# A change to a kernel

A Trainium2 kernel in Tile for eight cores. Each change is traced through the code before it is run; then its result is given, and at the end why.

## The inputs

From the reference program:

~~~python
kernel_name = 'mk_conv_preact_d1_conv_nchw256_r2_e9e849'
_drawn_inputs = setup_float32
def setup_float32(seed: int=0):
    np.random.seed(seed)
    _w = jnp.asarray
    def _rec_inputs():
        import jax
        import jax.numpy as jnp
        _gk = jax.random.key(0)
        x = -8.268e-05 + 0.9999 * jax.random.normal(jax.random.fold_in(_gk, 1), (4, 128, 112, 112), jnp.float32)
        return x
    x = _rec_inputs()
    def _L0_conv_setup():
        import jax, jax.numpy as jnp
        import numpy as np
        WS = 7
        HEADS = 8
        SHIFT = WS // 2
        key = jax.random.key(0)
        k1, k2, k3 = jax.random.split(key, 3)
        B, C, H, W = (4, 128, 112, 112)
        x = jax.random.normal(k1, (B, C, H, W), dtype=jnp.float32)
        w_qkv = jax.random.normal(k2, (3 * C, C), dtype=jnp.float32) * (1.0 / np.sqrt(C))
        b_qkv = jax.random.normal(k3, (3 * C,), dtype=jnp.float32) * 0.02
        return {'x': x, 'w_qkv': w_qkv, 'b_qkv': b_qkv}
    _L0_conv_all = _L0_conv_setup()
    _L0_conv_in = {k: v for k, v in _L0_conv_all.items() if k in ('w_qkv', 'b_qkv')}
    del _L0_conv_all
    return {'x': x, 'L0_conv_w_qkv': _L0_conv_in['w_qkv'], 'L0_conv_b_qkv': _L0_conv_in['b_qkv']}
def setup_float32(seed=0):
    import zlib
    import numpy as np
    out = dict(_drawn_inputs(seed))
    spreads = {}
    factors = {}
    for name, (base, spread) in spreads.items():
        noise = np.random.default_rng([zlib.crc32(name.encode()), seed]).standard_normal(out[name].shape)
        drawn = base * np.exp(spread * noise) if base else spread * noise
        out[name] = jnp.asarray(drawn.astype(out[name].dtype))
    for name, factor in factors.items():
        out[name] = (out[name] * factor).astype(out[name].dtype)
    return out
def setup_inputs():
    return {k: jnp.asarray(v).astype(jnp.bfloat16) for k, v in setup_float32(0).items()}
~~~

## The kernel

This version passes the check below.

~~~python
from concourse import mybir, bass
from concourse.libnrt import ArmIdentity, logical_to_physical_core_id
from concourse.kernels.custom_comms.operand import get_peer_info
from concourse.masks import make_identity
BF = mybir.dt.bfloat16
F32 = mybir.dt.float32
ALU = mybir.AluOpType
ACTF = mybir.ActivationFunctionType
AX = mybir.AxisListType
ET = mybir.EngineType
B, C, H, W = 4, 128, 112, 112
NSTEP = 8
BLK = 784
N_ARMS = 256
def input_shard_spec():
    return {}
def _peer_pa(arm, r):
    lg = arm.logical - arm.logical % 8 + r
    phys = logical_to_physical_core_id(lg, arm.node_id_4, trn_type="TRN2")
    return ArmIdentity(arm.node_id_4 * 128 + phys, n=N_ARMS).pa
def _mask(src, dst):
    return get_peer_info(src, dst).peer_dma_mask
def exact(tc, nc, x, b, out, cst, wk, psP, psS, ident, mask8, wps_i, bqs, nmx):
    bvc = cst.tile([128, 1], BF, name="fbv")
    nc.sync.dma_start(out=bvc[:], in_=b[256:384].rearrange("(p o) -> p o", o=1))
    for i in range(B):
        wi = wps_i[i]
        bp = psP.tile([128, 392], F32, name="fbp", tag="p")
        nc.tensor.matmul(bp[:, 0:1], wi[:, 2, :], nmx[:, i, 0, 17:18], start=True, stop=False)
        nc.tensor.matmul(bp[:, 0:1], wi[:, 2, :], nmx[:, i, 1, 17:18], start=False, stop=True)
        vb = cst.tile([128, 1], F32, name=f"fvb{i}")
        nc.vector.tensor_tensor(out=vb[:], in0=bp[:, 0:1], in1=bvc[:], op=ALU.add)
        with tc.For_i(0, 16) as wr:
            ra = nc.sync.snap(wr * 7 + 3)
            rb = nc.sync.snap((wr * 7 + 7) % 112)
            xt = wk.tile([128, BLK + 8], BF, name="fx", bufs=1)
            yt = wk.tile([128, BLK + 8], BF, name="fy", bufs=1)
            nc.sync.dma_start(out=xt[:, 0:448], in_=x[i, :, bass.ds(ra, 4), :].rearrange("c h w -> c (h w)"))
            nc.sync.dma_start(out=xt[:, 448:784], in_=x[i, :, bass.ds(rb, 3), :].rearrange("c h w -> c (h w)"))
            nc.vector.tensor_copy(out=xt[:, 784:787], in_=xt[:, 0:3])
            for j in range(16):
                xv = xt[:, 3:787].rearrange("c (r j k) -> c j r k", r=7, k=7)[:, j]
                yv = yt[:, 3:787].rearrange("c (r j k) -> c j r k", r=7, k=7)[:, j]
                xw = wk.tile([128, 49], BF, name="fxw", bufs=1)
                nc.vector.tensor_copy(out=xw[:].rearrange("c (r k) -> c r k", k=7), in_=xv)
                qp = psP.tile([128, 392], F32, name="fqp", tag="p")
                nc.tensor.matmul(qp[:, 0:49], wi[:, 0, :], xw[:], start=True, stop=True)
                nc.tensor.matmul(qp[:, 49:98], wi[:, 1, :], xw[:], start=True, stop=True)
                nc.tensor.matmul(qp[0:49, 128:256], xw[:], wi[:, 2, :], start=True, stop=True)
                qs = wk.tile([128, 49], BF, name="fqs", bufs=1)
                nc.vector.tensor_scalar(out=qs[:], in0=qp[:, 0:49], scalar1=bqs[i], scalar2=None, op0=ALU.add)
                ks = wk.tile([128, 8, 49], BF, name="fks", bufs=1)
                nc.vector.tensor_tensor(out=ks[:], in0=qp[:, 49:98].unsqueeze(1).to_broadcast([128, 8, 49]), in1=mask8[:].unsqueeze(2).to_broadcast([128, 8, 49]), op=ALU.mult)
                vs = wk.tile([49, 128], BF, name="fvs", bufs=1)
                nc.vector.tensor_copy(out=vs[:], in_=qp[0:49, 128:256])
                S = psS.tile([128, 2, 512], F32, name="S")
                nc.tensor.matmul(S[0:49, 0, 0:392], qs[:], ks[:].rearrange("c h q -> c (h q)"), start=True, stop=True)
                sv = S[0:49, 0, 0:392].rearrange("q (h k) -> q h k", k=49)
                mx = wk.tile([49, 8], F32, name="fmx", bufs=1)
                nc.vector.tensor_reduce(out=mx[:], in_=sv, axis=AX.X, op=ALU.max)
                e = wk.tile([49, 8, 49], F32, name="fe", bufs=1)
                nc.vector.tensor_tensor(out=e[:], in0=sv, in1=mx[:].unsqueeze(2).to_broadcast([49, 8, 49]), op=ALU.subtract)
                nc.scalar.activation(out=e[:], in_=e[:], func=ACTF.Exp, scale=0.25)
                sm = wk.tile([49, 8], F32, name="fsm", bufs=1)
                nc.vector.tensor_reduce(out=sm[:], in_=e[:], axis=AX.X, op=ALU.add)
                nc.vector.reciprocal(out=sm[:], in_=sm[:])
                pn = wk.tile([49, 8, 49], BF, name="fpn", bufs=1)
                nc.vector.tensor_tensor(out=pn[:], in0=e[:], in1=sm[:].unsqueeze(2).to_broadcast([49, 8, 49]), op=ALU.mult)
                tp = psP.tile([128, 8, 50], BF, name="ftp", tag="p")
                for h in range(8):
                    nc.tensor.transpose(tp[0:49, h, 0:49], pn[:, h, :], ident[0:49, 0:49])
                pt = wk.tile([49, 8, 49], BF, name="fpt", bufs=1)
                nc.vector.tensor_copy(out=pt[:], in_=tp[0:49, :, 0:49])
                op = psP.tile([128, 128], F32, name="fop", tag="p")
                for h in range(8):
                    nc.tensor.matmul(op[0:49, h * 16:h * 16 + 16], pt[:, h, :], vs[:, h * 16:h * 16 + 16], start=True, stop=True)
                on = wk.tile([49, 128], BF, name="fon", bufs=1)
                nc.vector.tensor_copy(out=on[:], in_=op[0:49, :])
                yp = psP.tile([128, 50], BF, name="fyp", tag="p")
                nc.tensor.transpose(yp[:, 0:49], on[:], ident[0:49, 0:49])
                nc.vector.scalar_tensor_tensor(out=yv, in0=yp[:, 0:49].rearrange("c (r k) -> c r k", k=7), scalar=vb[:], in1=xv, op0=ALU.add, op1=ALU.add)
            nc.vector.tensor_copy(out=yt[:, 0:3], in_=yt[:, 784:787])
            nc.sync.dma_start(out=out[i, :, bass.ds(ra, 4), :].rearrange("c h w -> c (h w)"), in_=yt[:, 0:448])
            nc.sync.dma_start(out=out[i, :, bass.ds(rb, 3), :].rearrange("c h w -> c (h w)"), in_=yt[:, 448:784])
def kernel(tc, ins, outs):
    nc = tc.nc
    x, w, b = ins["x"], ins["L0_conv_w_qkv"], ins["L0_conv_b_qkv"]
    out = outs[0]
    from contextlib import ExitStack
    with ExitStack() as es, ExitStack() as es2:
        cst = es.enter_context(tc.sbuf_pool(name="cst", bufs=1))
        wk = es.enter_context(tc.sbuf_pool(name="wk", bufs=3))
        psS = es.enter_context(tc.psum_pool(name="psS", bufs=2))
        psO = es.enter_context(tc.psum_pool(name="psO", bufs=1))
        psP = es.enter_context(tc.psum_pool(name="psP", bufs=2))
        pid = nc.sync.partition_id()
        row0 = nc.sync.snap(pid * 14)
        roww = nc.sync.snap((pid * 14 + 14) % 112)
        xs = [[cst.tile([128, BLK + 8], BF, name=f"x{i}{j}") for j in range(2)] for i in range(B)]
        for i in range(B):
            nc.sync.dma_start(out=xs[i][0][:, 0:784], in_=x[i, :, bass.ds(row0 + 3, 7), :].rearrange("c h w -> c (h w)"))
            nc.sync.dma_start(out=xs[i][1][:, 0:448], in_=x[i, :, bass.ds(row0 + 10, 4), :].rearrange("c h w -> c (h w)"))
            nc.sync.dma_start(out=xs[i][1][:, 448:784], in_=x[i, :, bass.ds(roww, 3), :].rearrange("c h w -> c (h w)"))
        imgs = [[cst.tile([128, BLK], BF, name=f"img{s}_{q}")[:] for q in range(7)] for s in range(NSTEP - 1)]
        img7 = cst.tile([128, 7, BLK + 6], BF, name="img7")
        imgs.append([img7[:, q] for q in range(7)])
        recv = [cst.tile([16 if k == 0 else 48, 128], F32, name=f"recv{k}") for k in range(2)]
        es2.enter_context(tc.manual_schedule(engines={ET.PE, ET.Activation, ET.DVE, ET.Pool}))
        wraw = cst.tile([128, 3, 128], BF, name="wraw")
        nc.scalar.dma_start(out=wraw[:], in_=w[:, :].rearrange("(a o) c -> o a c", a=3))
        bqb = cst.tile([128, 1], BF, name="bqb")
        nc.scalar.dma_start(out=bqb[:], in_=b[0:128].rearrange("(p o) -> p o", o=1))
        bvt = cst.tile([1, 128], BF, name="bvt")
        nc.scalar.dma_start(out=bvt[:], in_=b[256:384].rearrange("(o p) -> o p", o=1))
        nc.scalar.preload_act_table(ACTF.Exp)
        ident = cst.tile([128, 128], BF, name="ident")
        make_identity(nc, ident[:])
        nmx = cst.tile([128, B, 2, 32], BF, name="nmx")
        e17 = cst.tile([1, 32], BF, name="e17")
        vblf = [cst.tile([113, 1088], BF, name=f"vblk{k}") for k in range(3)]
        vblk = [t[:].rearrange("p (a b c) -> p a b c", a=8, b=4) for t in vblf]
        ksb = [cst.tile([128, 8, 2, 64], BF, name=f"ks{k}") for k in range(3)]
        onb = [[cst.tile([128, 4, 8, 16], BF, name=f"on{i}{k}") for k in range(2)] for i in range(B)]
        ys = [cst.tile([128, BLK + 8], BF, name=f"y{s}") for s in range(NSTEP)]
        rd = cst.tile([113, 16, 4, 8], F32, name="rd")
        xws = [[cst.tile([128, 16, 64], BF, name=f"xw{i}{j}") for j in range(2)] for i in range(B)]
        mhalf = cst.tile([128, 4], F32, name="mhalf")
        nc.gpsimd.memset(mhalf[:], -0.5)
        nc.gpsimd.memset(nmx[:], 0.0)
        for k in range(3):
            nc.gpsimd.memset(ksb[k][:, :, :, 49:64], 0.0)
            nc.gpsimd.memset(vblf[k][:].bitcast(F32), 0.0)
        nc.gpsimd.memset(e17[:], 0.0)
        nc.gpsimd.memset(e17[:, 17:19], 1.0)
        Ob = [psO.tile([128, 512], F32, name=f"O{u}") for u in range(2)]
        for u in range(2):
            nc.vector.memset(Ob[u][:], 1.0)
        nc.gpsimd.memset(img7[:, :, BLK:], 1.0)
        nc.gpsimd.memset(ys[NSTEP - 1][:, BLK:], 1.0)
        mm = cst.tile([113, 2, 2], F32, name="mm")
        nc.vector.memset(mm[:, 1], 1.0)
        okm = cst.tile([113, 2], F32, name="okm")
        flg = cst.tile([1, 1], mybir.dt.int32, name="flg")
        onec = cst.tile([128, 1], BF, name="onec")
        nc.gpsimd.memset(onec[:], 1.0)
        g32 = cst.tile([128, 32], F32, name="g32")
        nc.vector.tensor_reduce(out=g32[:], in_=ident[:].rearrange("p (g j) -> p g j", j=4), axis=AX.X, op=ALU.add)
        gm = cst.tile([128, 32, 4], F32, name="gm")
        nc.vector.tensor_scalar(out=gm[:], in0=g32[:].unsqueeze(2).to_broadcast([128, 32, 4]), scalar1=1.0 / 32.0, scalar2=None, op0=ALU.mult)
        sel = []
        for n in (1, 3):
            if n == 1:
                sl = cst.tile([16, 1, 1, 3], F32, name="sel1")
                nc.vector.tensor_reduce(out=sl[:, 0, 0, 0:2], in_=ident[0:16, 0:16].rearrange("p (r s) -> p s r", s=2), axis=AX.X, op=ALU.add)
                nc.vector.tensor_scalar(out=sl[:, 0, 0, 2:3], in0=sl[:, 0, 0, 0:1], scalar1=-1.0, scalar2=None, op0=ALU.mult)
                sl = sl[:].rearrange("p a b c -> p (a b c)")
            else:
                sl = cst.tile([48, 3, 3], F32, name="sel3b")
                nc.vector.tensor_reduce(out=sl[:, :, 0:2], in_=ident[0:48, 0:48].rearrange("p (r i s) -> p i s r", i=3, s=2), axis=AX.X, op=ALU.add)
                nc.vector.tensor_scalar(out=sl[:, :, 2], in0=sl[:, :, 0], scalar1=-1.0, scalar2=None, op0=ALU.mult)
                sl = sl[:].rearrange("p a b -> p (a b)")
            sel.append(sl)
        mev = cst.tile([128, 1], F32, name="mev")
        mod = cst.tile([128, 1], F32, name="mod")
        idv = ident[:].rearrange("p (h e d) -> p h e d", e=2, d=16)
        nc.vector.tensor_reduce(out=mev[:], in_=idv[:, :, 0, :], axis=AX.XY, op=ALU.add)
        nc.vector.tensor_reduce(out=mod[:], in_=idv[:, :, 1, :], axis=AX.XY, op=ALU.add)
        mask8 = cst.tile([128, 8], F32, name="mask8")
        nc.vector.tensor_reduce(out=mask8[:], in_=ident[:].rearrange("p (h d) -> p h d", d=16), axis=AX.X, op=ALU.add)
        rows2 = cst.tile([128, 1], F32, name="rows2")
        nc.vector.tensor_reduce(out=rows2[:], in_=ident[:, 113:115], axis=AX.X, op=ALU.add)
        nrow = cst.tile([128, 1], F32, name="nrow")
        nc.vector.tensor_scalar(out=nrow[:], in0=ident[:, 114:115], scalar1=-1.0, scalar2=None, op0=ALU.mult)
        identx = cst.tile([128, 98], BF, name="identx")
        nc.vector.tensor_scalar(out=identx[:].rearrange("p (a q) -> p a q", a=2), in0=ident[:].rearrange("p (a q) -> p a q", a=2)[:, :, 0:49], scalar1=rows2[:], scalar2=None, op0=ALU.add)
        for i in range(B):
            for j in range(2):
                if i < 2:
                    nc.vector.memset(xws[i][j][:, :, 49:64], 0.0)
                else:
                    nc.scalar.mul(xws[i][j][:, :, 49:64], ident[:, 0:1].unsqueeze(2).to_broadcast([128, 16, 15]), 0.0)
        def mkxw(i, j, hf, eng):
            xt, xw = xs[i][j], xws[i][j]
            cp = nc.scalar.copy if eng == "A" else nc.gpsimd.tensor_copy
            if hf == 0:
                cp(out=xt[:, 784:787], in_=xt[:, 0:3])
            v = slice(hf * 8, hf * 8 + 8)
            cp(
                out=xw[:, v, 0:49].rearrange("c j (r k) -> c j r k", k=7),
                in_=xt[:, 3:787].rearrange("c (r j k) -> c j r k", r=7, k=7)[:, v],
            )
        cc = es2.enter_context(tc.collective(
            replica_groups=[list(range(8))],
            shared_outs=[t for im in imgs[:-1] for t in im] + [img7[:]] + [t[:] for t in recv],
            sems=2 * NSTEP + 2,
        ))
        ssem, rsem = cc.sems[:2 * NSTEP], cc.sems[2 * NSTEP:]
        mine = [cst.tile([2 if k == 0 else 6, 128], F32, name=f"mine{k}") for k in range(2)]
        def bstats(i, j, st):
            for q in range(2):
                nc.vector.bn_stats(out=st[:, j * 2 + q, :], in_=xs[i][j][:, q * 392:q * 392 + 392])
        def baggr(st, mv):
            nc.vector.bn_aggr(out=mv, in_=st)
            nc.vector.scalar_tensor_tensor(out=mv[:, 1:2], in0=mv[:, 0:1], scalar=mv[:, 0:1], in1=mv[:, 1:2], op0=ALU.mult, op1=ALU.add)
        def gmat(mv, dst, n):
            gps = Ob[0][:, 272:400]
            nc.tensor.matmul(gps[0:2 * n, :], mv, gm[:].rearrange("p g j -> p (g j)"), start=True, stop=True)
            nc.scalar.copy(out=dst, in_=gps[0:2 * n, :])
        sts = [cst.tile([128, 4, 6], F32, name=f"st{i}") for i in range(B)]
        mva = cst.tile([128, B, 2], F32, name="mva")
        mvs = [mva[:, i, :] for i in range(B)]
        def bcast(k):
            cc.remote_dma_broadcast_einops(recv[k][:], mine[k][:], remote_sem=rsem[k], repeat="R p f -> S (R p) f")
            cc.wait_inc(rsem[k], 16, acquire=[recv[k][:]])
        wps = psP.tile([128, 3, 128], BF, name="wps", tag="p")
        for a in range(3):
            nc.tensor.transpose(wps[:, a, :], wraw[:, a, :], ident[:])
        wT = cst.tile([128, 3, 128], BF, name="wT")
        nc.scalar.copy(out=wT[:], in_=wps[:])
        sacc = cst.tile([128, 8], F32, name="sacc")
        junk = cst.tile([128, 784], BF, name="junk")
        def astat(i, j, c, sq):
            if sq:
                nc.scalar.activation(out=junk[:], in_=xs[i][j][:, 0:784], func=ACTF.Square, scale=float(1568.0 ** -0.5), accum_out=sacc[:, c:c + 1])
            else:
                nc.scalar.activation(out=junk[:], in_=xs[i][j][:, 0:784], func=ACTF.Copy, scale=1.0 / 1568.0, accum_out=sacc[:, c:c + 1])
        bstats(0, 0, sts[0])
        bstats(0, 1, sts[0])
        baggr(sts[0][:], mvs[0])
        mkxw(0, 0, 0, "P")
        mkxw(0, 0, 1, "P")
        mkxw(0, 1, 0, "P")
        mkxw(0, 1, 1, "P")
        astat(1, 0, 0, False)
        astat(1, 0, 2, True)
        gmat(mvs[0], mine[0][:], 1)
        bcast(0)
        astat(1, 1, 1, False)
        astat(1, 1, 3, True)
        astat(3, 0, 4, False)
        astat(3, 0, 5, True)
        for k in range(3):
            vh = vblk[k].rearrange("p w g (e f) -> p (w g) e f", f=17)
            nc.vector.memset(vh[0:49, :, 0, 16:17], 1.0)
            nc.vector.memset(vh[64:113, :, 1, 16:17], 1.0)
        bstats(2, 0, sts[2])
        bstats(2, 1, sts[2])
        mkxw(1, 0, 0, "P")
        mkxw(1, 0, 1, "P")
        wps_i = {}
        bqs = {}
        bvf = {}
        rss = {}
        def fold_a(i0, n, rk):
            aps = Ob[1][:, 468:484]
            nc.tensor.matmul(aps[:, 0:3 * n], rk[:], sel[0 if n == 1 else 1], start=True, stop=True)
            av = aps[:, 0:3 * n].rearrange("p (n t) -> p n t", t=3)
            ms = cst.tile([128, n, 3], F32, name=f"ms{i0}")
            ve = cst.tile([128, n], F32, name=f"ve{i0}")
            nc.vector.tensor_copy(out=ms[:], in_=av)
            nmb = ms[:, :, 2:3].to_broadcast([128, n, 2])
            hi = nmx[:, i0:i0 + n, 0, 17:19]
            yield
            nc.vector.tensor_tensor(out=ve[:], in0=ms[:, :, 0], in1=ms[:, :, 2], op=ALU.mult)
            nc.vector.tensor_copy(out=hi, in_=nmb)
            yield
            nc.vector.tensor_tensor(out=ve[:], in0=ve[:], in1=ms[:, :, 1], op=ALU.add)
            nc.vector.tensor_tensor(out=nmx[:, i0:i0 + n, 1, 17:19], in0=nmb, in1=hi, op=ALU.subtract)
            yield
            nc.vector.tensor_scalar(out=ve[:], in0=ve[:], scalar1=0.0, scalar2=1e-5, op0=ALU.max, op1=ALU.add)
            rs = cst.tile([128, n], F32, name=f"rs{i0}")
            nc.gpsimd.tensor_tensor(out=rs[:], in0=ve[:], in1=mhalf[:, 0:n], op=ALU.pow)
            for q in range(n):
                rss[i0 + q] = rs[:, q:q + 1]
            yield
        def fold_w(i):
            wi = cst.tile([128, 3, 128], BF, name=f"wp{i}")
            nc.vector.tensor_scalar(out=wi[:], in0=wT[:], scalar1=rss[i], scalar2=None, op0=ALU.mult)
            wps_i[i] = wi
        fb = {}
        def pe_bias(i0, n):
            bps = Ob[0][:, 468:472]
            for q in range(n):
                wi = wps_i[i0 + q]
                nc.tensor.matmul(bps[:, q:q + 1], wi[:, 0, :], nmx[:, i0 + q, 0, 17:18], start=True, stop=False)
                nc.tensor.matmul(bps[:, q:q + 1], wi[:, 0, :], nmx[:, i0 + q, 1, 17:18], start=False, stop=True)
            bqi = cst.tile([128, n], F32, name=f"bq{i0}")
            nc.vector.tensor_tensor(out=bqi[:], in0=bps[:, 0:n], in1=bqb[:].to_broadcast([128, n]), op=ALU.add)
            for q in range(n):
                bqs[i0 + q] = bqi[:, q:q + 1]
        def pe_vbias(i, S):
            wi = wps_i[i]
            for v in range(2):
                bp, cs = S[96:128, v, 392:456], slice(64 * v, 64 * v + 64)
                nc.tensor.matmul(bp, nmx[:, i, 0, :], wi[:, 2, cs], start=True, stop=False)
                nc.tensor.matmul(bp, nmx[:, i, 1, :], wi[:, 2, cs], start=False, stop=False)
                nc.tensor.matmul(bp, e17[:], bvt[:, cs], start=False, stop=True)
            fb[i] = S
        def ev_vbias(i):
            bp = fb[i][96:128, :, 392:456]
            bft = cst.tile([128, 128], BF, name=f"bvf{i}")
            bf = bft[96:128, :].rearrange("p (v c) -> p v c", v=2)
            nc.vector.tensor_copy(out=bf, in_=bp)
            nc.vector.scalar_tensor_tensor(out=bf, in0=bf, scalar=nrow[96:128, :], in1=bp, op0=ALU.mult, op1=ALU.add)
            for k in range(2):
                nc.gpsimd.tensor_copy(out=onb[i][k][96:128].rearrange("p a h d -> p a (h d)"), in_=bft[96:128, :].unsqueeze(1).to_broadcast([32, 4, 128]))
        qss, kss, Ss, Es, pq = {}, {}, {}, {}, {}
        def xh_(h):
            s, hf = divmod(h, 2)
            i, j = divmod(s, 2)
            return i, xws[i][j][:, hf * 8:hf * 8 + 8]
        def pe_q(h):
            i, xh = xh_(h)
            qp = psP.tile([128, 392], F32, name="qp", tag="p")
            nc.tensor.matmul(qp[:], wps_i[i][:, 0, :], xh[:, :, 0:49], start=True, stop=True)
            pq[h, "q"] = qp
        def ev_q(h):
            i, xh = xh_(h)
            qs = wk.tile([128, 8, 49], BF, name="qs")
            nc.scalar.activation(out=qs[:].rearrange("c j q -> c (j q)"), in_=pq[h, "q"][:], func=ACTF.Identity, bias=bqs[i])
            qss[h] = qs
        def pe_k(h):
            i, xh = xh_(h)
            kp = psP.tile([128, 392], F32, name="kp", tag="p")
            nc.tensor.matmul(kp[:], wps_i[i][:, 1, :], xh[:, :, 0:49], start=True, stop=True)
            pq[h, "k"] = kp
        def ev_k(h):
            kc = wk.tile([128, 392], BF, name="kc")
            nc.scalar.copy(out=kc[:], in_=pq[h, "k"][:])
            kv = kc[:].rearrange("c (j q) -> c j q", q=49)
            pq[h, "kv"] = kv
        def ev_km(h):
            ks, kv = ksb[h % 3], pq[h, "kv"]
            eng = nc.vector if h < KMV else nc.gpsimd
            eng.tensor_scalar(out=ks[:, :, 0, 0:49], in0=kv, scalar1=mev[:], scalar2=None, op0=ALU.mult)
            eng.tensor_scalar(out=ks[:, :, 1, 0:49], in0=kv, scalar1=mod[:], scalar2=None, op0=ALU.mult)
        def pe_v(h):
            i, xh = xh_(h)
            vp = psP.tile([128, 4, 128], F32, name="vp", tag="p")
            for k in range(4):
                nc.tensor.matmul(vp[:, k, :], xh[:, 2 * k:2 * k + 2].rearrange("c e q -> c (e q)"), wps_i[i][:, 2, :], start=True, stop=True)
            pq[h, "v"] = vp
        def ev_v(h, n):
            vh = vblk[h % 3].rearrange("p (k t) g (e f) -> p k t g e f", t=2, f=17)
            vpv = pq[h, "v"][:].rearrange("p w (g e d) -> p w g e d", e=2, d=16)
            e, t = divmod(n, 2)
            nc.vector.tensor_copy(out=vh[64 * e:64 * e + 49, :, t, :, e, 0:16], in_=vpv[64 * t:64 * t + 49, :, :, e, :])
        def pe_S(h, u, vb=None):
            S = psS.tile([128, 2, 512], F32, name="S")
            if vb is not None:
                pe_vbias(vb, S)
            for v in range(NF(h, u)):
                nc.tensor.matmul(S[:, v, 0:392], ident[:], xh_(h)[1][:, :, 0:49], start=True, stop=True)
            ks, qs = ksb[h % 3][:].rearrange("c k e q -> c k (e q)"), qss[h]
            for k in range(8):
                for v in range(2):
                    g = u * 2 + v
                    nc.tensor.matmul(S[:, v, k * 49:k * 49 + 49], ks[32 * g:32 * g + 32, k, :], qs[32 * g:32 * g + 32, k, :], start=True, stop=True)
            Ss[h, u] = S
        def ev_S(h, u):
            if u == 0:
                Es[h] = wk.tile([113, 4, 8, 49], BF, name="E")
            nc.scalar.activation(out=Es[h][:, 2 * u:2 * u + 2].rearrange("p g j q -> p g (j q)"), in_=Ss[h, u][0:113, :, 0:392], func=ACTF.Exp, scale=0.25)
        def pe_O(h, u):
            E, vb = Es[h], vblk[h % 3]
            for k in range(4 * u, 4 * u + 4):
                for g in range(4):
                    o0 = (k // 2 - 2 * u) * 136 + g * 34
                    p0 = 64 * (k % 2)
                    nc.tensor.matmul(Ob[u][p0:p0 + 49, o0:o0 + 34], E[:, g, k, :], vb[:, k, g, :], start=True, stop=True)
        def ev_rec(h, u):
            ov = Ob[u][0:113, 0:272].rearrange("p (a h f) -> p a h f", h=8, f=17)
            nc.vector.reciprocal(out=rd[:, h, 2 * u:2 * u + 2], in_=ov[:, :, :, 16])
        def ev_mul(h, u):
            ov = Ob[u][0:113, 0:272].rearrange("p (a h f) -> p a h f", h=8, f=17)
            r = rd[:, h, 2 * u:2 * u + 2]
            nc.vector.tensor_tensor(out=onb[h // 4][h % 2][0:113, 2 * u:2 * u + 2], in0=ov[:, :, :, 0:16], in1=r.unsqueeze(3).to_broadcast([113, 2, 8, 16]), op=ALU.mult)
        def pe_T(h, u):
            i, xh = xh_(h)
            nc.tensor.matmul(Ob[u][:, 272:468], ident[:], xh[:, 4 * u:4 * u + 4, 0:49], start=True, stop=False, skip_group_check=True)
            for a in range(2):
                nc.tensor.matmul(Ob[u][:, 272 + a * 98:370 + a * 98], onb[h // 4][h % 2][0:115, 2 * u + a].rearrange("p h d -> p (h d)"), identx[0:115, :], start=False, stop=(a == 1), skip_group_check=True)
        def ev_T(h, u):
            s, hf = divmod(h, 2)
            yr = ys[s][:, 3:787].rearrange("c (r q) -> c r q", r=7)[:, :, hf * 56:hf * 56 + 56].rearrange("c r (j k) -> c j r k", k=7)[:, 4 * u:4 * u + 4]
            tv = Ob[u][:, 272:468].rearrange("c (w r k) -> c w r k", r=7, k=7)
            nc.scalar.copy(out=yr, in_=tv)
            if hf == 1 and u == 1:
                nc.scalar.copy(out=ys[s][:, 0:3], in_=ys[s][:, 784:787])
        def bits(m):
            return bin(m).count("1")
        def send(arm, s):
            r = arm.logical % 8
            if r:
                tgt = _peer_pa(arm, 0)
                nb = [bits(_mask(_peer_pa(arm, q), tgt)) for q in range(1, 8)]
                c = 1 if nb[r - 1] < max(nb) else 0
                n = BLK + 6 if s == NSTEP - 1 else BLK
                cc.remote_dma(imgs[s][r - 1], ys[s][:, 0:n], remote_sem=ssem[2 * s + c], pid=tgt.pnc, routing_id=tgt.rid, dma_engine_mask=_mask(arm.pa, tgt))
        NH = 2 * NSTEP
        def NF(h, u):
            return 1 if u == 0 else 0
        KMV = 6
        def ok(h):
            return 0 <= h < NH
        for _ in fold_a(0, 1, recv[0]):
            pass
        mkxw(1, 1, 0, "P")
        mkxw(1, 1, 1, "P")
        nc.vector.bn_stats(out=sts[3][:, 0, :], in_=xs[3][1][:, 0:392])
        fold_w(0)
        pe_bias(0, 1)
        nc.vector.bn_stats(out=sts[3][:, 1, :], in_=xs[3][1][:, 392:784])
        fa = None
        def step_fa():
            if fa is not None:
                next(fa, None)
        def guard(q, k, h0, h1):
            rv = rd[:, h0:h1].rearrange("p h a b -> p (h a b)")
            nc.vector.tensor_reduce(out=mm[:, q, k:k + 1], in_=rv, axis=AX.X, op=ALU.min if q else ALU.max)
        def guard(q, k, h0, h1):
            rv = rd[:, h0:h1].rearrange("p h a b -> p (h a b)")
            nc.vector.tensor_reduce(out=mm[:, q, k:k + 1], in_=rv, axis=AX.X, op=ALU.min if q else ALU.max)
        pe_k(0)
        ev_k(0)
        pe_q(0)
        ev_q(0)
        ev_km(0)
        pe_k(1)
        ev_k(1)
        baggr(sts[2][:], mvs[2])
        baggr(sts[3][:, 0:2, :], mvs[3])
        nc.vector.tensor_tensor(out=mvs[1], in0=sacc[:, 0:4:2], in1=sacc[:, 1:4:2], op=ALU.add)
        nc.vector.scalar_tensor_tensor(out=mvs[3], in0=mvs[3], scalar=0.5, in1=sacc[:, 4:6], op0=ALU.mult, op1=ALU.add)
        ev_km(1)
        pe_q(1)
        pe_S(0, 0)
        pe_S(0, 1)
        ev_S(0, 0)
        ev_q(1)
        gmat(mva[:, 1:4, :].rearrange("p i t -> p (i t)"), mine[1][:], 3)
        bcast(1)
        ev_S(0, 1)
        pe_v(0)
        for n in range(4):
            ev_v(0, n)
        pe_k(2)
        ev_k(2)
        pe_S(1, 0)
        ev_S(1, 0)
        ev_km(2)
        pe_S(1, 1, 0)
        ev_vbias(0)
        pe_q(2)
        ev_q(2)
        pe_v(1)
        pe_k(3)
        ev_S(1, 1)
        ev_k(3)
        for it in range(0, NH):
            if it >= 2 and it % 2 == 0:
                for arm in tc.SwitchCoreId([ET.Pool], n=N_ARMS):
                    send(arm, it // 2 - 1)
            pe_O(it, 0)
            pe_O(it, 1)
            if it == 0:
                fa = fold_a(1, 3, recv[1])
                step_fa()
            if ok(it + 1):
                for n in range(4):
                    ev_v(it + 1, n)
                    step_fa()
            if it == NH - 2:
                guard(0, 0, 0, NH - 2)
            for u in range(2):
                ev_rec(it, u)
                ev_mul(it, u)
            if it == NH - 1:
                guard(0, 1, NH - 2, NH)
                guard(1, 1, 0, NH)
                nc.vector.tensor_scalar(out=okm[:], in0=mm[:, 0], scalar1=1e25, scalar2=None, op0=ALU.is_le)
                nc.vector.scalar_tensor_tensor(out=ys[NSTEP - 1][0:113, BLK + 4:BLK + 6], in0=mm[:, 1], scalar=1e-25, in1=okm[:], op0=ALU.is_ge, op1=ALU.mult)
            if ok(it + 3):
                ev_km(it + 3)
            if it in (0, 2, 3):
                fold_w(max(it, 1))
            if it == 0:
                for i in (2, 3):
                    for j in range(2):
                        for hf in range(2):
                            mkxw(i, j, hf, "P")
            if ok(it + 3):
                pe_q(it + 3)
                ev_q(it + 3)
            if ok(it + 2):
                pe_S(it + 2, 0)
                ev_S(it + 2, 0)
                vb_i = {1: 1, 4: 2, 5: 3}.get(it)
                pe_S(it + 2, 1, vb_i)
                if vb_i:
                    ev_vbias(vb_i)
            if ok(it + 4) and it != 0:
                pe_k(it + 4)
                ev_k(it + 4)
            if ok(it + 2):
                pe_v(it + 2)
            for u in range(2):
                pe_T(it, u)
                ev_T(it, u)
            if it == 0:
                pe_bias(1, 1)
                pe_k(4)
                ev_k(4)
            if it == 3:
                pe_bias(2, 2)
            if ok(it + 2):
                ev_S(it + 2, 1)
        def store(s, r, src):
            i, j = divmod(s, 2)
            r0 = 14 * r + 7 * j + 3
            n0 = min(7, H - r0)
            nc.sync.dma_start(out=out[i, :, r0:r0 + n0, :].rearrange("c h w -> c (h w)"), in_=src[:, 0:n0 * 112])
            if n0 < 7:
                nc.sync.dma_start(out=out[i, :, 0:7 - n0, :].rearrange("c h w -> c (h w)"), in_=src[:, n0 * 112:784])
        for arm in tc.SwitchCoreId([ET.Pool, ET.SP], n=N_ARMS):
            send(arm, NSTEP - 1)
            if arm.logical % 8 == 0:
                cc.wait_entry_barrier(synchronizes=[])
                nb = [bits(_mask(_peer_pa(arm, q), arm.pa)) for q in range(1, 8)]
                far = [q for q in range(1, 8) if nb[q - 1] < max(nb)]
                near = [q for q in range(1, 8) if q not in far]
                for s in range(NSTEP):
                    for c, grp in enumerate((near, far)):
                        if grp:
                            cc.wait_inc(ssem[2 * s + c], sum(nb[q - 1] for q in grp), acquire=[imgs[s][q - 1] for q in grp])
                for s in range(NSTEP):
                    store(s, 0, ys[s])
                    for q in near + far:
                        store(s, q, imgs[s][q - 1])
        fps = psP.tile([128, 16], F32, name="fps", tag="p")
        nc.tensor.matmul(fps[0:1, 0:14], onec[:], img7[:, :, BLK + 4:BLK + 6], start=True, stop=True)
        nc.tensor.matmul(fps[0:1, 14:16], onec[:], ys[NSTEP - 1][:, BLK + 4:BLK + 6], start=True, stop=True)
        fmn = cst.tile([1, 1], F32, name="fmn")
        nc.vector.tensor_reduce(out=fmn[:], in_=fps[0:1, 0:16], axis=AX.X, op=ALU.min)
        nc.vector.tensor_scalar(out=flg[:], in0=fmn[:], scalar1=127.5, scalar2=None, op0=ALU.is_lt)
        es2.close()
        _, (fv,) = nc.values_load_multi_w_load_instructions(flg[:], engines=[ET.PE, ET.Activation, ET.DVE, ET.SP, ET.Pool], min_val=0, max_val=1, skip_runtime_bounds_check_because="the flag is the 0 or 1 of a compare")
        with tc.If(fv != 0):
            exact(tc, nc, x, b, out, cst, wk, psP, psS, ident, mask8, wps_i, bqs, nmx)
~~~

## The check

Each version is built for the chip and then run in the instruction-level simulator with its race detector on. The run must end, and the outputs must be finite and agree with the reference within bounds. A version can fail by a data race, a semaphore race, a deadlock, NaN or inf, wrong values, a read of memory that it has not written, or a refusal by the build. The simulator fills memory that was never written with NaN and refuses most reads of bytes that still belong to an earlier tile. Tile gives a tile its slot at its first write; tiles of one tag take their slots in the order in which the code first writes them, while other ready work may be reordered; a deadlock over slots is found when the kernel is built. The race detector takes semaphore waits and drains, with what follows from them, as order. Queue order serves between TensorE's matmuls and transposes, except in the row-tile case below; on another engine it does not order a compute instruction's write after an earlier compute instruction's read, whatever the distance. It also counts as data races, when nothing orders them, two engines on one PSUM bank and 32-partition quadrant, reads included; two matmuls from different row tiles of one tiling mode into one bank and quadrant; and two Pool instructions in which different Q7 cores both read or both write the same 16 partitions, the cores being counted from each operand's start partition. A wait on an engine's compute instruction covers its earlier compute instructions. Most reads of SBUF or PSUM bytes last written under another tensor's name are refused, padding included.

## Change 1, to the kernel above

~~~diff
--- before.py
+++ after.py
@@ -217,6 +217,10 @@
             nc.tensor.transpose(wps[:, a, :], wraw[:, a, :], ident[:])
         wT = cst.tile([128, 3, 128], BF, name="wT")
         nc.scalar.copy(out=wT[:], in_=wps[:])
+        def fill(n, c=384):
+            S = psS.tile([128, 2, 512], F32, name="S")
+            for _ in range(n):
+                nc.tensor.matmul(S[:, 0, 0:c], ident[:], wT[:].rearrange("c a o -> c (a o)")[:, 0:c], start=True, stop=True)
         sacc = cst.tile([128, 8], F32, name="sacc")
         junk = cst.tile([128, 784], BF, name="junk")
         def astat(i, j, c, sq):
@@ -233,7 +237,9 @@
         mkxw(0, 1, 1, "P")
         astat(1, 0, 0, False)
         astat(1, 0, 2, True)
+        fill(6)
         gmat(mvs[0], mine[0][:], 1)
+        fill(3)
         bcast(0)
         astat(1, 1, 1, False)
         astat(1, 1, 3, True)
@@ -384,9 +390,10 @@
             s, hf = divmod(h, 2)
             yr = ys[s][:, 3:787].rearrange("c (r q) -> c r q", r=7)[:, :, hf * 56:hf * 56 + 56].rearrange("c r (j k) -> c j r k", k=7)[:, 4 * u:4 * u + 4]
             tv = Ob[u][:, 272:468].rearrange("c (w r k) -> c w r k", r=7, k=7)
-            nc.scalar.copy(out=yr, in_=tv)
+            cp = nc.vector.tensor_copy if u == 1 and h < NH - 2 else nc.scalar.copy
+            cp(out=yr, in_=tv)
             if hf == 1 and u == 1:
-                nc.scalar.copy(out=ys[s][:, 0:3], in_=ys[s][:, 784:787])
+                cp(out=ys[s][:, 0:3], in_=ys[s][:, 784:787])
         def bits(m):
             return bin(m).count("1")
         def send(arm, s):
@@ -408,6 +415,7 @@
         mkxw(1, 1, 0, "P")
         mkxw(1, 1, 1, "P")
         nc.vector.bn_stats(out=sts[3][:, 0, :], in_=xs[3][1][:, 0:392])
+        fill(6)
         fold_w(0)
         pe_bias(0, 1)
         nc.vector.bn_stats(out=sts[3][:, 1, :], in_=xs[3][1][:, 392:784])
@@ -415,9 +423,6 @@
         def step_fa():
             if fa is not None:
                 next(fa, None)
-        def guard(q, k, h0, h1):
-            rv = rd[:, h0:h1].rearrange("p h a b -> p (h a b)")
-            nc.vector.tensor_reduce(out=mm[:, q, k:k + 1], in_=rv, axis=AX.X, op=ALU.min if q else ALU.max)
         def guard(q, k, h0, h1):
             rv = rd[:, h0:h1].rearrange("p h a b -> p (h a b)")
             nc.vector.tensor_reduce(out=mm[:, q, k:k + 1], in_=rv, axis=AX.X, op=ALU.min if q else ALU.max)
@@ -449,30 +454,37 @@
         pe_S(1, 0)
         ev_S(1, 0)
         ev_km(2)
+        pe_O(0, 0)
+        pe_O(0, 1)
+        for u in range(2):
+            ev_rec(0, u)
+            ev_mul(0, u)
         pe_S(1, 1, 0)
         ev_vbias(0)
         pe_q(2)
         ev_q(2)
         pe_v(1)
+        ev_S(1, 1)
+        fa = fold_a(1, 3, recv[1])
+        step_fa()
         pe_k(3)
-        ev_S(1, 1)
         ev_k(3)
         for it in range(0, NH):
             if it >= 2 and it % 2 == 0:
                 for arm in tc.SwitchCoreId([ET.Pool], n=N_ARMS):
                     send(arm, it // 2 - 1)
-            pe_O(it, 0)
-            pe_O(it, 1)
-            if it == 0:
-                fa = fold_a(1, 3, recv[1])
-                step_fa()
+            if it:
+                pe_O(it, 0)
+                pe_O(it, 1)
             if ok(it + 1):
                 for n in range(4):
                     ev_v(it + 1, n)
+                    if n == 0 and it > 0:
+                        ev_T(it - 1, 1)
                     step_fa()
             if it == NH - 2:
                 guard(0, 0, 0, NH - 2)
-            for u in range(2):
+            for u in range(2 if it else 0):
                 ev_rec(it, u)
                 ev_mul(it, u)
             if it == NH - 1:
@@ -506,7 +518,8 @@
                 pe_v(it + 2)
             for u in range(2):
                 pe_T(it, u)
-                ev_T(it, u)
+                if u == 0 or it >= NH - 2:
+                    ev_T(it, u)
             if it == 0:
                 pe_bias(1, 1)
                 pe_k(4)
~~~

### Trace

1. Hunks in order.
 - `fill(n, c=384)` takes an `S` tile (psS, two slots of two banks) and runs matmuls into `S[:, 0, 0:384]`.
 - `fill(6)` and `fill(3)` go around `gmat(mvs[0], ...)`.
 - `ev_T` uses `nc.vector.tensor_copy` for `u == 1 and h < NH - 2`, also for the `ys[s][:, 0:3]` copy.
 - `fill(6)` goes before `fold_w(0)`; one of two identical `guard` definitions is removed.
 - `pe_O(0, u)`, `ev_rec(0, u)` and `ev_mul(0, u)` move ahead of `pe_S(1, 1, 0)` and `ev_vbias(0)`; `fold_a(1, 3, ...)` starts before the loop; `ev_S(1, 1)` goes before `pe_k(3)`.
 - In the loop, `ev_T(it - 1, 1)` runs after `ev_v(it + 1, 0)`; at the end of a trip `ev_T(it, 1)` stays only for `it >= NH - 2`.

2. `fill`. Operands: `ident` [128,128] BF and `wT` viewed as [128,384] BF, written by `nc.scalar.copy(out=wT[:], ...)` just above `fill`. The output is 384 fp32 = 1536 bytes, inside one 2 KiB bank. PSUM banks: psS 2×2, psO 2, psP 2, which is 8 of 8, unchanged because `S` is the same tag. Three fills are first written before `pe_S(0, 0)`: slots 0, 1, 0. Then `pe_S(0, 0)` takes slot 1 and `pe_S(0, 1)` slot 0. Could that wait for ever? Each fill tile has only TensorE accessors, and nothing later holds it, so it is released. Does stale data reach `ev_S`? It reads `[0:113, :, 0:392]`, and the 8 × 49 columns are all rewritten with `start=True`. No fault here.

3. The removed `guard` is textually the same as the one that remains; no instruction leaves with it.

4. Does `fold_a` still make the right number of steps? Before the loop there is one `step_fa()`, then four at it = 0, so five `next` calls for four yields, as before. `rss[1..3]` is set before the fourth yield, and `fold_w(1)` at it = 0 comes after. `aps = Ob[1][:, 468:484]` with `start=True` clears bits of that bank but not data, as the Trainium skill's PSUM page states, and `ev_mul(0, 1)` was issued earlier in code order. This closes.

5. Does the moved `pe_O(0, u)` have its inputs? `ev_S(0, 0)` and `ev_S(0, 1)` have filled `Es[0]`, and `ev_v(0, n)` for n = 0..3 has filled `vblk[0]`; the ones columns were set earlier. The inputs are there.

6. What of the output `onb[0][0]`? `ev_mul(0, u)` writes `onb[h // 4][h % 2][0:113, 2 * u:2 * u + 2]`, so partitions 0..112, with both u covering all four `a`. `ev_vbias(0)` then issues `nc.gpsimd.tensor_copy(out=onb[i][k][96:128] ...)` for k = 0, 1 over all four `a`. Partitions 96..112 are in both. Previously `ev_vbias(0)` preceded `ev_mul(0, ...)`, which repaired the overlap; now the bias copy comes last.
 The bias rows 96..112 are rows 0..16 of the 32-row result. `nmx` is nonzero only in columns 17 and 18, and `e17` likewise, so those rows are zero. Partitions 64..112 hold the odd window's 49 queries, so queries 32..48 of every odd window in half 0 become zero before `pe_T(0, u)` reads `onb[...][0:115]`. This is a finite error on every core: attention lost for 17 of 49 queries in four windows.

7. Is the later `ev_T` safe in PSUM? Trip it = 1: `pe_T(0, 1)` wrote `Ob[1][:, 272:468]`; `pe_O(1, 1)` writes columns 0..271 of the same bank; `ev_T(0, 1)` then reads 272..467. `start=True` clears bits, not bytes, so the data survives. `pe_T(1, 1)` is after that read in code order, and Tile orders the two engines by bank. The target dtype is BF in SBUF and the source fp32 in PSUM, legal for VectorE. The PSUM side closes.

8. Does every h get its `ev_T(h, 1)`? Trips it = 1..14 give h = 0..13; `ok(it + 1)` holds at it = 14 and fails at 15. Trips 14 and 15 give h = 14 and 15 at their ends. Each is emitted once.

9. Who reads `ys[s]`, and when? `send(arm, it // 2 - 1)` stands at the top of every even trip from 2 and reads `ys[s][:, 0:784]` through `cc.remote_dma`. Trip it = 2 sends s = 0. The pieces of `ys[0]` are: h = 0, u = 0 (end of trip 0), h = 0, u = 1 (trip 1), h = 1, u = 0 (end of trip 1), h = 1, u = 1. The last has moved: `ev_T(it - 1, 1)` with it = 2 is h = 1, issued after the `send`, after `pe_O(2, ...)` and `ev_v(3, 0)`. It writes windows 12..15 in all seven rows, and the wrap bytes `ys[0][:, 0:3]`.
 Is an earlier writer of those bytes present? `ys` are separate cst tiles, and the only memset is `ys[NSTEP - 1][:, BLK:]`. None exists for `ys[0]`.

10. Could reordering save it? Pool and DVE are under `manual_schedule`, and Tile's dependences follow code order: the send reads first, so the later VectorE write is made to wait for that read rather than the reverse. The read thus meets unwritten bytes on each schedule, for ranks 1..7 (`if r:`).
 Middle trip it = 8: send s = 3, while `ev_T(7, 1)`, which completes `ys[3]`, follows. Trip it = 14: send s = 6, while `ev_T(13, 1)` follows. The final send, s = 7, comes after `ev_T(15, 1)` and is whole. So seven of eight steps go out incomplete.

11. Forecast: the certain and earliest fault is the remote DMA at trip 2, which reads `ys[0]` bytes that no instruction has written; the simulator holds NaN there, so NaN in the output is the same fault's second face. The wrong half-0 values of step 6 would only show at the comparison. The read of unwritten memory ranks first.

Verdict before the run: it reads memory that it has not written, or goes out of bounds (chance of passing: 2 in 100).

### Result

The version read memory that it had not written, or went out of bounds.

~~~text
concourse.bass_interp.WorkerFailure: Worker process crashed during simulation: 2 (exit code 1), 3 (exit code 1), 4 (exit code 1), 5 (exit code 1), 6 (exit code 1), 7 (exit code 1), 8 (exit code 1)
Worker 2 raised RuntimeError: Attempt to read data for sbuf tensor y0_213 (id: 86) accessed memory that's partially uninitialized
(The other workers' errors are in this exception's `raised`, and on stderr.)
~~~

## Trying a fix

Step 9 found this fault: `y0_213` is `ys[0]`, and worker 2 meets its unwritten bytes because `send(arm, 0)` precedes `ev_T(1, 1)` at trip 2. Each loop send must follow `ev_T(it - 1, 1)`. Step 6's overwrite of `onb[0][0]` also needs `ev_mul(0, u)` after `ev_vbias(0)`.

~~~diff
--- before.py
+++ after.py
@@ -457,9 +457,9 @@
         pe_O(0, 0)
         pe_O(0, 1)
+        pe_S(1, 1, 0)
+        ev_vbias(0)
         for u in range(2):
             ev_rec(0, u)
             ev_mul(0, u)
-        pe_S(1, 1, 0)
-        ev_vbias(0)
         pe_q(2)
         ev_q(2)
@@ -471,7 +471,4 @@
         ev_k(3)
         for it in range(0, NH):
-            if it >= 2 and it % 2 == 0:
-                for arm in tc.SwitchCoreId([ET.Pool], n=N_ARMS):
-                    send(arm, it // 2 - 1)
             if it:
                 pe_O(it, 0)
@@ -483,4 +480,7 @@
                         ev_T(it - 1, 1)
                     step_fa()
+            if it >= 2 and it % 2 == 0:
+                for arm in tc.SwitchCoreId([ET.Pool], n=N_ARMS):
+                    send(arm, it // 2 - 1)
             if it == NH - 2:
                 guard(0, 0, 0, NH - 2)
~~~

At trips 2, 4, ..., 14 the send now follows `ev_T(it - 1, 1)`, so all 784 columns of `ys[it // 2 - 1]` are written; `ok(it + 1)` holds on each of them. `ev_mul(0, u)` again writes rows 96 to 112 last. No tile or semaphore is added. The new wait of VectorE on the Pool bias copies closes no cycle, since those copies need only earlier work. A race hidden by the first fault in `fill` or the later PSUM reads is the remaining risk. Chance of passing: 87 in 100.

The patched version passed the check.

The run confirms that the patched order passes; it was not run on a chip. The patch cures the unwritten read: each loop send follows the last `ev_T` of its tile, and the deferred calls stay. It gives up the early place of `ev_rec(0, u)` and `ev_mul(0, u)` before `pe_S(1, 1, 0)` and `ev_vbias(0)`. The send could also stand directly after `ev_T(it - 1, 1)`. No run tested the `ev_mul` hunk alone.

## Why change 1 failed

A remote DMA takes its source as the code before it leaves it. Tile keeps dependences in code order, so a send that reads first makes the later write wait. Before the change `ev_T(it, 1)` stood in its own trip, ahead of the next trip's send.

On a chip the output would be wrong: the failing order would push stale bytes of `ys[0]` to `ys[6]` to rank 0, which stores them (not run).

The trace in hindsight. Steps 9 and 10 decided it, and they hold: no earlier writer of those bytes exists, and code order makes the write wait. Recounting gives the same seven sends, s = 0 to 6 at trips 2 to 14, and a whole s = 7. The printed error settles the read of `ys[0]` for worker 2. Workers 3 to 8 are listed only as crashed; that they met the same read follows from `if r:` in `send`. Step 11's NaN was not seen, since the simulator refused the read.

Step 6's second fault was not shown by a run: the failing one stopped before the comparison, and the try mended both at once. Its arithmetic holds: partitions 96 to 112 are 17 queries, 32 to 48, in four odd windows, overwritten with zeros. The patched version does not have it, because `pe_S(1, 1, 0)` and `ev_vbias(0)` now come before `ev_mul(0, u)`.

To carry over. When a change moves a write of a tile later, for example into the next loop trip, list every piece of that tile and check that the moved one still precedes, in code order, each read that needs its bytes, a remote send included.
